# A change to a kernel

A Trainium2 kernel in raw Bass. Each change is traced through the code before it is run; then its result is given, and at the end why.

## The inputs

From the reference program:

~~~python
kernel_name = 'mk_gnn_preln_d2_gnn_r8_14eea4'
~~~

The reference program's inputs, by name, type and shape:

~~~text
x: float32 [12500, 32]
src: int32 [400000]
dst: int32 [400000]
edge_attr_32: float32 [400000, 32]
edge_attr_4: float32 [400000, 4]
edge_weight: float32 [400000]
L1_gnn_W1: float32 [32, 64]
L1_gnn_b1: float32 [64]
L1_gnn_W2: float32 [64, 256]
L1_gnn_b2: float32 [256]
L1_gnn_si_w0: float32 [8, 8]
L1_gnn_si_w1: float32 [8, 8]
~~~

## The kernel

This version passes the check below. Parts that the changes do not touch are left out, as marked.

~~~python
from contextlib import ExitStack
import concourse.bass as bass
from concourse import mybir
P = 128
G = 5
SUP = G * P
HALF = SUP // 2
WIN = 32
R0 = 6
R1 = 6
MUL = 8
D = 4 * MUL
HID = 64
BLK = MUL * MUL
WN = 4 * BLK
PC = 5 * MUL
C110 = 3 ** -0.5
PEG = 3
BATCH = 3
GB = 8
GT = G - 1
JG = 4
EPS = 1e-5
# ... lines 24 to 26 left out
ALU = mybir.AluOpType
ACT = mybir.ActivationFunctionType
AX = mybir.AxisListType.X
def largest_divisor(n, most):
    return max(k for k in range(1, most + 1) if n % k == 0)
def gnn_two_layers(nc, x, src_t, src_pe, dst_flat, dst_t, ew_t, ft_sh, w1_2, b1_2, w2_2, si_mat, iota,
                   rows, ident, stacked, b2_2, marks, out):
    N = x.shape[0]
    T = src_t.shape[1]
    S = T // G
    NP = largest_divisor(N, 125)
    J = N // NP
    GR = J // JG
    GU = largest_divisor(GR, 5)
    CH = GR // GU
    SPP = largest_divisor(S, 125)
    SK = S // SPP
    NWIN = -(-N // WIN)
    AW = NWIN * WIN + WIN
    NC = -(-N // (GB * P))
    KD = NC * GB * D
    assert NC * D <= 512
    assert J % JG == 0 and S // R0 >= 2 and GU >= 2
    def on_pe(r):
        return r % 2 == 0
    def nth(b, r, k=0):
        return (b - 1) * (R1 // 2) + (r + k) // 2
    def arrivals(b, r):
        return 16 * (G + b * (GT if on_pe(r) else G))
    def uses(r):
        return S // R0 + (1 if r < S % R0 else 0)
    def before(b, r, ring, k):
        return b + (r - k) // ring, (r - k) % ring
    with ExitStack() as ctx:
        def sb(name, shape, dt=F32):
            return ctx.enter_context(nc.sbuf_tensor(name, shape, dt))
        def psum(name, shape):
            return ctx.enter_context(nc.psum_tensor(name, shape, F32))
        def sem(name):
            return ctx.enter_context(nc.semaphore(name))
        def sems(name, ring):
            return [sem(f"{name}{r}") for r in range(ring)]
        h0_dram = nc.dram_tensor("h0_table", [N, D], F32).ap()
        h1_dram = nc.dram_tensor("h1_table", [N, D], F32).ap()
        base_dram = nc.dram_tensor("base_table", [S], I32).ap()
        key_dram = nc.dram_tensor("key_table", [S, 1, P], F32).ap()
        span_dram = nc.dram_tensor("span_table", [S], I32).ap()
        w_ps = psum("w_ps", [P, 2, 3, 512])
        hp_ps = psum("hp_ps", [P, 512])
        sc_ps = psum("sc_ps", [P, 512])
        wts_ps = [w_ps[:, q].rearrange("p k n -> p (k n)")[:, 0:G * WN].rearrange("p (g n) -> p g n", g=G)
                  for q in range(2)]
        sums_ps = sc_ps[:, 0:MUL * PC]
        sums_i = sums_ps.rearrange("p (i c) -> p i c", i=MUL)
        total1_ps = [w_ps[0:D, q, 2, 384:384 + WIN] for q in range(2)]
        fold_ps = w_ps[:].rearrange("p q k n -> p (q k) n")
        total0_ps = [fold_ps[0:D, PEG + q, 0:WIN] for q in range(2)]
        hidden_ps = [w_ps[:, q, 1:3, 0:HALF // 2] for q in range(2)]
        iota_ps = sc_ps[:, MUL * PC:MUL * PC + WIN]
        rows_ps = sc_ps[:, MUL * PC + WIN:MUL * PC + WIN + GB]
        acc = sb("acc", [D, AW])
        x_sb = sb("x_sb", [NP, J * D])
        big = sb("big", [P, max(J * D, KD)])
        st_sum, st_neg, st_var = (sb(n, [NP, J]) for n in ("st_sum", "st_neg", "st_var"))
        st_eps, st_std, st_inv = (sb(n, [NP, J]) for n in ("st_eps", "st_std", "st_inv"))
        stage_flat = sb("stage", [P, max(GU * NP, 3 * KD // 2)])
        squares = sb("squares", [P, J * D])
        stage = stage_flat[:, 0:GU * NP].rearrange("p (k n) -> p k n", k=GU)
        feat = sb("feat", [P, max(GU, 2 * BATCH), JG * D])
        prod_flat = sb("prod", [P, 3 * G * MUL * PC])
        idx_all = sb("idx_all", [P, T], I32)
        ew_all = squares[:, 0:T]
        dst_sb = prod_flat[0:SPP, 0:SK * SUP].bitcast(I32)
        key_part = prod_flat[0:SPP, SK * SUP:SK * (SUP + P)].bitcast(I32)
        key_low = prod_flat[0:SPP, SK * (SUP + P):SK * (SUP + 2 * P)]
        rel_sb = sb("rel_sb", [P, T])
# ... lines 103 to 106 left out
        least_i, span_i = sb("least_i", [SPP, SK], I32), sb("span_i", [SPP, SK], I32)
        iota_sb = sb("iota_sb", [P, WIN])
        rows_sb = sb("rows_sb", [P, GB])
        wide_dst, wide_near = sb("wide_dst", [P, G]), sb("wide_near", [P, G])
        id_sb = sb("id_sb", [P, P])
        stacked_sb = sb("stacked_sb", [P, WIN])
        reduced_sb = sb("reduced_sb", [P, 2, MUL, 4])
        one_sb = sb("one_sb", [P, 1])
        w1_sb = sb("w1_sb", [P, P])
        b1_sb = sb("b1_sb", [P, 1])
        w2_sb = sb("w2_sb", [P, WN])
        b2_sb, b2_rest = sb("b2_sb", [P, 2 * WN]), sb("b2_rest", [P, 2, 2 * WN])
        marks_sb = sb("marks_sb", [P, 3])
# ... lines 120 to 129 left out
        scalars = sb("scalars", [P, 2, G, MUL])
        near = sb("near", [P, G, WIN])
        vsh = sb("vsh", [P, G, MUL, 3])
        p011 = sb("p011", [P, G, MUL, MUL])
        t011 = sb("t011", [P, G, MUL])
        prod = prod_flat[:].rearrange("p (t g i c) -> p t g i c", t=3, g=G, i=MUL)
        tail = sb("tail", [P, G, 3 * MUL])
        parts = stage_flat[:, 0:3 * KD // 2].bitcast(BF16).rearrange("p (t c b d) -> p t c b d", t=3, c=NC, b=GB)
        flat_parts = parts.rearrange("p t c b d -> p t (c b d)")
        table = big[:, 0:KD]
        table_halves = [slice(0, KD // 2), slice(KD // 2, KD)]
        pick = [prod[:, t].rearrange("p g i c -> p (g i c)")[:, 0:GB * P // 2].bitcast(BF16).rearrange(
            "p (b e) -> p b e", b=GB) for t in range(PEG)]
# ... lines 143 to 157 left out
        cleared, ones_set = sem("cleared"), sem("ones_set")
# ... lines 159 to 176 left out
            sem(n) for n in ("pick1_ready", "picked1", "group1_step", "selected1"))
        idx1_ready, z1_in, ft_in = (sems(n, R1) for n in ("idx1_ready", "z1_in", "ft_in"))
        hidpre_ready, hid_ready, wts_ready, wts_used = (
            sem(n) for n in ("hidpre_ready", "hid_ready", "wts_ready", "wts_used"))
        scalars_ready, coef_ready, hot1_ready, near_ready = (
            sem(n) for n in ("scalars_ready", "coef_ready", "hot1_ready", "near_ready"))
        prod_step, msg1_ready, sum1_ready, sum1_reduced, acc1_done = (
            sem(n) for n in ("prod_step", "msg1_ready", "sum1_ready", "sum1_reduced", "acc1_done"))
        def supertiles(eng, ring, body, lag=0, written_out=0):
            full = S // ring - written_out
            for s in range(ring):
                body(0, s, s)
            with eng.Fori(1, full) as b:
                for r in range(ring):
                    body(b, r, None)
            for s in range(full * ring, S + lag):
                body(s // ring, s % ring, s)
        def groups(eng, body):
            for k in range(GU):
                body(k, k, True, 0)
            if GR > GU:
                with eng.Fori(1, GR // GU) as g:
                    for k in range(GU):
                        body(g * GU + k, k, False, g)
        assert JG * D == P and G == 5 and 4 * WN == 1024
        def stage_columns(op, n, k, js, staged):
            for j in js:
                col = acc[:, 0:N].rearrange("r (p j) -> r j p", p=NP)[:, bass.ds(n * JG + j, 1), :]
                last = op(stage[j * D:(j + 1) * D, k:k + 1], col)
            last.then_inc(staged, 1)
# ... lines 207 to 210 left out
        wide_partial, wide_reduced = sem("wide_partial"), sem("wide_reduced")
        def if_wide(eng):
            eng.wait_ge(span_ready, 1)
            return eng.If(eng.value_load(span_max[0:1, 0:1], min_val=0, max_val=N - 1) >= WIN)
        block = ctx.enter_context(nc.Block())
        @block.sync
        def _(sp):
# ... lines 218 to 226 left out
            def store_features(turn, dram):
                for c in range(CH):
                    sp.wait_ge(h_ready, turn * CH + c + 1)
                    cols = slice(c * J // CH * D, (c + 1) * J // CH * D)
                    sp.dma_start(dram.rearrange("(p j) d -> p (j d)", p=NP)[:, cols], big[0:NP, cols]).then_inc(h_out, 16)
# ... lines 232 to 236 left out
            def load_blocks(rows, first, last):
                return sp.dma_start(table[:, first * D:last * D].rearrange("a (k d) -> a k d", d=D),
                                    rows[first * P:last * P].rearrange("(k a) d -> a k d", a=P))
            def load_last_block(rows):
                whole = N // P
                return sp.dma_start(table[0:N - whole * P, whole * D:(whole + 1) * D], rows[whole * P:N])
# ... lines 243 to 245 left out
                def load_piece(q):
                    load_blocks(h0_dram, cuts[q], cuts[q + 1]).then_inc(table_in, 16)
# ... lines 248 to 263 left out
            def load_keys(b, r, s):
                n, count = b * R0 + r, BATCH if s is None else min(BATCH, S - s)
                if s is None or s >= R0:
                    sp.wait_ge(pick_ready, n - R0 + BATCH)
                    sp.nop(nofuse=True)
                sp.dma_start(key[:, r:r + count, :],
                             key_dram[bass.ds(n, count)].rearrange("s a e -> a s e").to_broadcast([P, count, P])
                             ).then_inc(keys_in[r // BATCH], 16)
            def load0(b, r, s):
                if s == 0:
                    sp.wait_ge(key_out, 16)
                if r % BATCH == 0:
                    load_keys(b, r, s)
                if s == R0 - 1:
                    load_tables()
                    sp.dma_start(idx_all[:, rest_cols], src_t[:, rest_cols]).then_inc(idx_in[1], 16)
                    sp.dma_start(ew_all[:, rest_cols], ew_t[:, rest_cols]).then_inc(ew_in[1], 16)
            supertiles(sp, R0, load0)
            def wide_loads(layer, loads):
                with if_wide(sp):
                    with sp.Fori(0, S) as n:
                        sp.wait_ge(wide_free[layer], n + 1)
                        sp.dma_start(idx[:, 0, :], src_t[:, bass.ds(n * G, G)]).then_inc(wide_in[layer], 16)
                        for to, of in loads:
                            sp.dma_start(to, of[n]).then_inc(wide_in[layer], 16)
                    sp.wait_ge(wide_free[layer], S + 1)
            wide_loads(0, [])
            store_features(1, h1_dram)
            def load1(b, r, s):
                n = b * R1 + r
                if s is None or s >= R1:
                    sp.wait_ge(hidpre_ready, n - R1 + 1)
                    sp.nop(nofuse=True)
                    sp.wait_ge(msg1_ready, n - R1 + 1)
                    sp.nop(nofuse=True)
                sp.dma_start(ft_sh_sb[:, r, :], ft_sh[n]).then_inc(ft_in[r], 16)
                def load_keys1(first, count):
                    sp.dma_start(key1[:, 0:count, :], key_dram[bass.ds(first, count, 2)].rearrange("s a e -> a s e")
                                 .to_broadcast([P, count, P])).then_inc(keys1_in, 16)
                if s == R1 - 1:
                    sp.wait_ge(turned, GR)
# ... lines 305 to 322 left out
            sp.wait_ge(res_out, 16 * CH)
        @block.gpsimd
        def _(pool):
            pool.memset(acc[:], 0.0).then_inc(cleared, 1)
            pool.memset(one_sb[:], 1.0).then_inc(ones_set, 1)
            pool.memset(ones_sb[:], 1.0).then_inc(ones_set, 1)
            def gathers(ring, rows, idx_ready, z_in, used, tiles_of):
                def gather(b, r, s):
                    n = b * ring + r
                    pool.wait_ge(idx_ready[r], b + 1)
                    if s is None or s >= ring:
                        pool.nop(nofuse=True)
                        pool.wait_ge(used, n - ring + 1)
                    pool.nop(nofuse=True)
                    for u in range(tiles_of(r, s)):
                        pool.indirect_dma_start(
                            z[:, r, u, :], None, rows,
                            bass.IndirectOffsetOnAxis(ap=idx[:, r, u:u + 1], axis=0)).then_inc(z_in[r], 16)
                return gather
            pool.wait_ge(ones_set, 2)
            pool.nop(nofuse=True)
            pool.wait_ge(h_out, 16 * CH)
            pool.memset(table[:, N // P * D:KD], 0.0).then_inc(table_padded, 1)
            supertiles(pool, R0, gathers(R0, h0_dram, idx0_ready, z0_in, sum0_ready, lambda r, s: GT))
            def wide_gathers(layer, rows, loads):
                with if_wide(pool):
                    with pool.Fori(0, S) as n:
                        pool.wait_ge(wide_in[layer], (n + 1) * 16 * loads)
                        pool.nop(nofuse=True)
                        for u in range(G):
                            pool.indirect_dma_start(
                                z[:, 0, u, :], None, rows,
                                bass.IndirectOffsetOnAxis(ap=idx[:, 0, u:u + 1], axis=0)).then_inc(wide_z[layer], 16)
            wide_gathers(0, h0_dram, 1)
            def pool_stages(layer):
                pool.wait_ge((acc0_done, acc1_done)[layer], S)
                with if_wide(pool):
                    pool.wait_ge(wide_free[layer], S + 1)
                def stage_share(n, k, first, g):
                    if not first:
                        pool.wait_ge(folded[layer], n - GU + 1)
                        pool.nop(nofuse=True)
                    stage_columns(pool.tensor_copy, n, k, (3,), pool_staged[layer])
                groups(pool, stage_share)
            pool_stages(0)
            pool.wait_ge(folded[0], GR)
            pool.wait_ge(h_out, 32 * CH)
            pool.nop(nofuse=True)
            def tiles1(r, s):
                return GT if on_pe(r) and (s is None or s >= R1) else G
# ... lines 373 to 376 left out
        def _(act):
# ... lines 378 to 386 left out
            def copy_indices(n, r, ready):
                nc.scalar.activation(idx[:, r, :], idx_all[:, bass.ds(n * G, G)], ACT.Copy).then_inc(ready[r], 1)
# ... lines 389 to 419 left out
            def act_stages(staged, folded):
                def stage_share(n, k, first, g):
                    if not first:
                        act.wait_ge(folded, n - GU + 1)
                        act.nop(nofuse=True)
                    stage_columns(lambda to, of: nc.scalar.activation(to, of, ACT.Copy), n, k, (0, 1, 2), staged)
                groups(act, stage_share)
# ... lines 427 to 439 left out
            def copy_turned(n, k):
                act.wait_ge(turned, n + 1)
                nc.scalar.activation(stage[:, k], fold_ps[:, k, 0:NP], ACT.Copy
                                     ).then_inc(turned_copied, 1)
            def si_copies(n, k, first, g):
                stage_feat(n, k, first, g)
                if not first or k >= 1:
                    copy_turned(n - 1, (k - 1) % GU)
            groups(act, si_copies)
            copy_turned(GR - 1, GU - 1)
            def relu_hidden(q):
                return nc.scalar.activation(hid[:, q].rearrange("p (h e) -> p h e", h=2), hidden_ps[q], ACT.Relu, bias=b1_sb[:])
            def scale_rows(n, r, q, selection=lambda: None):
                selection()
                nc.scalar.activation(scalars[:, q], z[:, r].rearrange("p g (i c) -> p g i c", c=4)[:, :, :, 0], ACT.Copy
                                     ).then_inc(scalars_ready, 1)
                for u in range(G):
                    last = nc.scalar.activation(coef[:, q, u, :, 1:5], z[:, r, u, :].rearrange("p (i c) -> p i c", c=4),
                                                ACT.Copy, scale=sh_sb[:, r, u, 0:1])
                last.then_inc(coef_ready, 1)
            def relu(b, r, s):
                n = b * R1 + r
                if s is None or s < S:
                    if s == 0:
                        act.wait_ge(ones_set, 2)
                    act.wait_ge(hidpre_ready, n + 1)
                    if s is None or s >= 2:
                        act.wait_ge(wts_ready, n - 1)
                    relu_hidden(r % 2).then_inc(hid_ready, 1)
                if s == 0:
                    return
                bv, v = before(b, r, R1, 1)
                if s is None or s >= 2:
                    act.wait_ge(hot1_ready, n - 1)
                for u in range(G):
                    last = nc.scalar.activation(near[:, u, :], iota_sb[:], ACT.Abs, scale=-1.0,
                                                bias=rel_sb[:, bass.ds((n - 1) * G + u, 1)])
                last.then_inc(near_ready, 1)
                act.wait_ge(z1_in[v], arrivals(bv, v))
                act.wait_ge(ft_in[v], (bv + 1) * 16)
                if s is None or s >= 3:
                    act.wait_ge(wts_used, n - 2)
                def row_selected():
                    if on_pe(v) and (s is None or s > R1):
                        act.wait_ge(selected1, nth(bv, v) + 1)
# ... lines 485 to 490 left out
                    act.wait_ge(table1_in, 16 * (1 + (N % P > 0)))
                if s in (1, 2):
                    for h, half in enumerate(table_halves):
                        if s == 2:
                            act.wait_ge(split1_dve, h + 1)
                        nc.scalar.activation(flat_parts[:, s - 1, half], table[:, half], ACT.Copy).then_inc(split1_act, 1)
            supertiles(act, R1, relu, lag=1, written_out=1)
            act.wait_ge(acc1_done, S)
            with if_wide(act):
                with act.Fori(0, S) as n:
                    act.wait_ge(hidpre_ready, n + S + 1)
                    act.nop(nofuse=True)
                    relu_hidden(0).then_inc(hid_ready, 1)
# ... lines 504 to 511 left out
        def _(pe):
# ... lines 513 to 536 left out
            def wide_sums(layer, before, sums):
                with if_wide(pe):
                    with pe.Fori(0, S) as n:
                        before(n)
                        with pe.Fori(0, NWIN) as w:
                            pe.wait_ge(wide_hot[layer], n * NWIN + w + 1)
                            pe.nop(nofuse=True)
                            sums(n * NWIN + w).then_inc(wide_sum[layer], 1)
            def wide_sums0(turn):
                for u in range(G):
                    mm = pe.matmul(total0_ps[0], z[:, 0, u, :], onehot[:, 0, u, :],
                                   start=(u == 0), stop=(u == G - 1))
                return mm
            wide_sums(0, lambda n: None, wide_sums0)
            pe.wait_ge(const_in, 16 * 10)
            def folds(layer):
                def fold(n, k, first, g):
                    pe.wait_ge(act_staged[layer], n + 1)
                    pe.wait_ge(pool_staged[layer], n + 1)
                    if not first:
                        pe.wait_ge(added[layer], n - GU + 1)
                    pe.matmul(fold_ps[0:NP, k, 0:P], stage[:, k], id_sb[:], start=True, stop=True
                              ).then_inc(folded[layer], 1)
                groups(pe, fold)
            folds(0)
            pe.wait_ge(si_scaled, 1)
            pe.wait_ge(ones_set, 2)
            def self_interaction(n, k):
                pe.wait_ge(turned_copied, n + 1)
                pe.matmul(fold_ps[0:NP, k, P:2 * P], stage[:, k], si_sb[:],
                          start=True, stop=True).then_inc(si_done, 1)
            def turn(n, k, first, g):
                pe.wait_ge(feat_staged, n + 1)
                if first:
                    pe.wait_ge(added[0], GR)
                else:
                    pe.wait_ge(si_added, n - GU + 1)
                pe.transpose(fold_ps[:, k, 0:NP], feat[0:NP, k], id_sb[0:NP, 0:NP]).then_inc(turned, 1)
                if not first or k >= 1:
                    self_interaction(n - 1, (k - 1) % GU)
            groups(pe, turn)
            self_interaction(GR - 1, GU - 1)
            def hidden(r, q):
                for h in range(2):
                    rows = slice(h * HID, (h + 1) * HID)
                    mm = pe.matmul(hidden_ps[q][:, h], w1_sb[rows, :], ft_sb[rows, r, :], start=True, stop=True)
                return mm
            def weights(q):
                for k, cols in enumerate((2 * WN, 2 * WN, WN)):
                    rows = slice(32 * k, 32 * k + 3)
                    pe.matmul(w_ps[:, q, k, 0:cols], ones_sb[rows, :], b2_rows[rows, 0:cols], start=True, stop=False)
                for j in range(2):
                    for k in range(2):
                        half = slice(k * HID, (k + 1) * HID)
                        pe.matmul(w_ps[:, q, k, j * WN:(j + 1) * WN], hid[half, q, j * P:(j + 1) * P], w2_sb[half, :],
                                  start=False, stop=(j == 1))
                for k in range(2):
                    half = slice(k * HID, (k + 1) * HID)
                    mm = pe.matmul(w_ps[half, q, 2, 0:WN], hid[half, q, 2 * P:HALF], w2_sb[half, :], start=False, stop=True)
                return mm
            def window_sums(r, v):
                quarter = MUL * PC // 4
                def columns(u):
                    return prod[:, v, u].rearrange("p i c -> p (i c)")
                def part(k):
                    return slice(k * WIN, (k + 1) * WIN)
                for u in range(G - 1):
                    pe.matmul(sums_ps[part(u), :], onehot[:, r, u, :], columns(u), start=True, stop=False)
                for k in range(4):
                    cols = slice(k * quarter, (k + 1) * quarter)
                    mm = pe.matmul(sums_ps[part(k), cols], onehot[:, r, G - 1, :], columns(G - 1)[:, cols],
                                   start=False, stop=True)
                return mm
            def fold_sums(k, q):
                return pe.matmul(total1_ps[q], reduced_sb[:, k].rearrange("p o c -> p (o c)"), stacked_sb[:],
                                 start=True, stop=True)
            def edge_layer(b, r, s):
                n = b * R1 + r
                q = r % 2
                if s == 0:
                    pe.wait_ge(si_added, GR)
                    pe.wait_ge(bias_ready, 1)
                if s is None or 2 <= s <= S + 1:
                    pe.wait_ge(wts_used, n - 1)
                elif s >= S + 2:
                    pe.wait_ge(acc1_done, n - 5)
                if s is None or s < S:
                    pe.wait_ge(ft_in[r], (b + 1) * 16)
                    hidden(r, q).then_inc(hidpre_ready, 1)
                def half_gather():
                    ahead = 2 if on_pe(r) else 3
                    i, t = nth(b, r, ahead), (r + ahead) // 2 % PEG
                    if s == 3:
                        pe.wait_ge(split1_dve, 4)
                    if not on_pe(r):
                        pe.wait_ge(pick1_ready, i + 1)
                        if s is None or s > 3:
                            pe.wait_ge(group1_step, i * 3)
                    for blk in range(GB // 2, GB) if on_pe(r) else range(GB // 2):
                        for p in range(3):
                            mm = pe.matmul(picked_ps, pick1[t][:, blk, :], parts[:, p, :, blk, :],
                                           start=(blk == 0 and p == 0), stop=(blk == GB - 1 and p == 2))
                    if on_pe(r):
                        mm.then_inc(picked1, 1)
                def edge_sums():
                    v = (r - 3) % R1
                    pe.wait_ge(msg1_ready, n - 2)
                    pe.wait_ge(hot1_ready, n - 2)
                    if s is None or s >= 4:
                        pe.wait_ge(sum1_reduced, n - 3)
                    window_sums(v, v % 3).then_inc(sum1_ready, 1)
                gathers_half = s is None or R1 <= s + (2 if on_pe(r) else 3) < S
                if gathers_half and s != 3:
                    half_gather()
                if s is None or 3 <= s <= S + 2:
                    edge_sums()
                if gathers_half and s == 3:
                    half_gather()
                if s is None or s < S:
                    pe.wait_ge(hid_ready, n + 1)
                if s is None or s >= 4:
                    pe.wait_ge(sum1_reduced, n - 3)
                    total = fold_sums(q, q)
                if s is None or s < S:
                    weights(q).then_inc(wts_ready, 1)
                else:
                    total.then_inc(wts_ready, 1)
            supertiles(pe, R1, edge_layer, lag=4, written_out=1)
            def wide_weights(n):
                pe.wait_ge(wide_in[1], (n + 1) * 32)
                pe.nop(nofuse=True)
                hidden(0, 0).then_inc(hidpre_ready, 1)
                pe.wait_ge(hid_ready, n + S + 1)
                pe.nop(nofuse=True)
                weights(0).then_inc(wts_ready, 1)
            def wide_sums1(turn):
                window_sums(0, 0).then_inc(wide_partial, 1)
                pe.wait_ge(wide_reduced, turn + 1)
                pe.nop(nofuse=True)
                return fold_sums(0, 0)
# ... lines 677 to 679 left out
        def _(dve):
            def view(t):
                return t[0:NP, 0:J * D].rearrange("p (j d) -> p j d", d=D)
            def centre(of, first, count, step, ready, at):
                def columns(t):
                    return view(t)[:, bass.ds(first, count), :]
                def column_stats(t):
                    return t[:, bass.ds(first, count)]
                dve.wait_ge(ready, at)
                nc.vector.tensor_reduce(column_stats(st_sum), columns(of), AX, ALU.add).then_inc(norm_step, 1)
                dve.wait_ge(norm_step, step + 1)
                nc.vector.tensor_scalar(column_stats(st_neg), column_stats(st_sum), -1.0 / D, None, ALU.mult
                                        ).then_inc(norm_step, 1)
# ... lines 693 to 755 left out
            def tile_columns(t, n):
                return t[:, bass.ds(n * G, G)]
            def one_hots(n, r, slots):
                return nc.vector.tensor_tensor(
                    onehot[:, r], slots.unsqueeze(1).to_broadcast([P, G, WIN]),
                    tile_columns(rel_sb, n).unsqueeze(2).to_broadcast([P, G, WIN]), ALU.is_equal)
            def first_column(n):
                return dve.value_load(base_row[0:1, bass.ds(n, 1)], min_val=0, max_val=N - 1)
            def take_sums(n, s, base, done, total_ps):
                if s is None or s >= 1:
                    dve.wait_ge(done, n)
                at = acc[:, bass.ds(base, WIN)]
                nc.vector.tensor_tensor(at, at, total_ps, ALU.add).then_inc(done, 1)
            def make_pick(n, b, r, s):
                k = r % PEG
                dve.wait_ge(keys_in[r // BATCH], (b + 1) * 16)
                if s is None or s >= PEG:
                    dve.wait_ge(picked, n - PEG + 1)
                nc.vector.tensor_tensor(pick[k], rows_ps.unsqueeze(2).to_broadcast([P, GB, P]),
                                        key[:, r].unsqueeze(1).to_broadcast([P, GB, P]), ALU.is_equal
                                        ).then_inc(pick_ready, 1)
# ... lines 777 to 810 left out
            def wide_supertiles(layer, before, last_add, total_ps, between=lambda turn: None):
                free, stepped, hot, summed = wide_free[layer], wide_step[layer], wide_hot[layer], wide_sum[layer]
                added = wide_added[layer]
                with if_wide(dve):
                    dve.wait_ge(last_add, S)
                    dve.nop(nofuse=True)
                    dve.engine_nop().then_inc(free, 1)
                    with dve.Fori(0, S) as n:
                        dve.wait_ge(wide_z[layer], (n + 1) * 16 * G)
                        dve.nop(nofuse=True)
                        before(n)
                        rel = tile_columns(rel_sb, n)
                        nc.vector.tensor_scalar(wide_near[:], rel, float(WIN), float(2 * AW), ALU.is_lt, ALU.mult
                                                ).then_inc(stepped, 1)
                        nc.vector.tensor_tensor(wide_dst[:], rel, base_bc[:, bass.ds(n, 1)].to_broadcast([P, G]),
                                                ALU.add).then_inc(stepped, 1)
                        dve.wait_ge(stepped, n * 3 + 2)
                        nc.vector.tensor_tensor(wide_dst[:], wide_dst[:], wide_near[:], ALU.add).then_inc(stepped, 1)
                        dve.wait_ge(stepped, n * 3 + 3)
                        dve.nop(nofuse=True)
                        with dve.Fori(0, NWIN) as w:
                            turn = n * NWIN + w
                            nc.vector.tensor_tensor(
                                onehot[:, 0], iota_sb[:].unsqueeze(1).to_broadcast([P, G, WIN]),
                                wide_dst[:].unsqueeze(2).to_broadcast([P, G, WIN]), ALU.is_equal).then_inc(hot, 1)
                            between(turn)
                            dve.wait_ge(summed, turn + 1)
                            dve.nop(nofuse=True)
                            nc.vector.tensor_scalar(wide_dst[:], wide_dst[:], float(-WIN), None, ALU.add
                                                    ).then_inc(added, 1)
                            at = acc[:, bass.ds(w * WIN, WIN)]
                            nc.vector.tensor_tensor(at, at, total_ps, ALU.add).then_inc(added, 1)
                            dve.wait_ge(added, turn * 2 + 2)
                            dve.nop(nofuse=True)
                        dve.engine_nop().then_inc(free, 1)
            def wide_messages0(n):
                nc.vector.tensor_tensor(z[:, 0], z[:, 0], tile_columns(ew_all, n).unsqueeze(2).to_broadcast([P, G, D]),
                                        ALU.mult)
            wide_supertiles(0, wide_messages0, acc0_done, total0_ps[0])
            def group_columns(t, n):
                return t[0:NP, bass.ds(n * JG * D, JG * D)]
            def add_folded(layer, to, n, k):
                dve.wait_ge(folded[layer], n + 1)
                nc.vector.tensor_tensor(group_columns(to, n), group_columns(x_sb, n), fold_ps[0:NP, k, 0:JG * D],
                                        ALU.add).then_inc(added[layer], 1)
            def add0(n, k, first, g):
                add_folded(0, squares, n, k)
                if k == GU - 1:
                    centre(squares, g * (GU * JG), GU * JG, g * 4 + 4, added[0], n + 1)
            groups(dve, add0)
            normalise(1, 4 * (1 + CH))
            def add_si(n, k, first, g):
                dve.wait_ge(si_done, n + 1)
                nc.vector.tensor_tensor(group_columns(x_sb, n), group_columns(x_sb, n), fold_ps[0:NP, k, P:P + JG * D],
                                        ALU.add).then_inc(si_added, 1)
            groups(dve, add_si)
            STEPS = 5
            def reduce_sums(k):
                nc.vector.tensor_reduce(reduced_sb[:, k, :, 0],
                                        sums_i[:, :, 0:2 * MUL].rearrange("p i (b o) -> p o i b", b=2),
                                        mybir.AxisListType.XY, ALU.add)
                return nc.vector.tensor_reduce(reduced_sb[:, k, :, 1:4].rearrange("p o m -> p m o"),
                                               sums_i[:, :, 2 * MUL:PC].rearrange("p i (m o) -> p m o i", m=3),
                                               AX, ALU.add)
            def products(n, r, q, v, ready, take, gathered, reduce):
                def step(i):
                    dve.wait_ge(prod_step, n * STEPS + i)
                wts = w_ps[:, q].rearrange("p k n -> p (k n)")[:, 0:G * WN].rearrange("p (e c) -> p e c", c=4 * MUL)
                cf = coef[:, q].rearrange("p g i c -> p (g i) c")
# ... lines 880 to 882 left out
                nc.vector.tensor_tensor(vsh[:], z_g[:, :, :, 1:4], sh1.unsqueeze(2).to_broadcast([P, G, MUL, 3]),
                                        ALU.mult).then_inc(prod_step, 1)
                step(1)
                nc.vector.tensor_reduce(cf[:, :, 0], vsh[:].rearrange("p g i m -> p (g i) m"), AX, ALU.add
                                        ).then_inc(prod_step, 1)
                dve.wait_ge(scalars_ready, n + 1)
                dve.wait_ge(wts_ready, ready)
                nc.vector.tensor_tensor(p011[:], wts[:, :, 2 * MUL:3 * MUL].rearrange("p (g o) i -> p g o i", g=G),
                                        scalars[:, q].unsqueeze(2).to_broadcast([P, G, MUL, MUL]), ALU.mult
                                        ).then_inc(prod_step, 1)
                take()
                dve.wait_ge(coef_ready, n + 1)
                nc.vector.tensor_tensor(pr[:, :, 2 * MUL:PC].rearrange("p e (m o) -> p e m o", m=3),
                                        wts[:, :, 3 * MUL:4 * MUL].unsqueeze(2).to_broadcast([P, G * MUL, 3, MUL]),
                                        cf[:, :, 2:5].unsqueeze(3).to_broadcast([P, G * MUL, 3, MUL]), ALU.mult)
                step(2)
                nc.vector.tensor_tensor(pr[:, :, 0:2 * MUL].rearrange("p e (b o) -> p e b o", b=2),
                                        wts[:, :, 0:2 * MUL].rearrange("p e (b o) -> p e b o", b=2),
                                        cf[:, :, 0:2].unsqueeze(3).to_broadcast([P, G * MUL, 2, MUL]), ALU.mult
                                        ).then_inc(wts_used, 1)
                gathered()
                step(3)
                nc.vector.tensor_reduce(t011[:], p011[:], AX, ALU.add
                                        ).then_inc(prod_step, 1)
                reduce()
                step(4)
                nc.vector.tensor_tensor(tail[:].rearrange("p g (m o) -> p g m o", m=3),
                                        t011[:].unsqueeze(2).to_broadcast([P, G, 3, MUL]),
                                        sh1.unsqueeze(3).to_broadcast([P, G, 3, MUL]), ALU.mult).then_inc(prod_step, 1)
                step(5)
                dve.wait_ge(wts_used, n + 1)
                first_rows = prod[:, v, :, 0, 2 * MUL:PC]
                nc.vector.tensor_tensor(first_rows, first_rows, tail[:], ALU.add).then_inc(msg1_ready, 1)
            def make_pick1(b, r, s):
                t = r // 2
                dve.wait_ge(keys1_in, (b + 1) * 16)
                if s is None or s >= R1:
                    dve.wait_ge(picked1, nth(b, r) + 1)
                nc.vector.tensor_tensor(pick1[t], rows_ps.unsqueeze(2).to_broadcast([P, GB, P]),
                                        key1[:, t].unsqueeze(1).to_broadcast([P, GB, P]), ALU.is_equal
                                        ).then_inc(pick1_ready, 1)
# ... lines 924 to 936 left out
                dve.wait_ge(group1_step, done + 3)
                nc.vector.tensor_reduce(z[:, v, GT, :], group1_prod, AX, ALU.add
                                        ).then_inc(selected1, 1)
            def layer1(b, r, s):
                n = b * R1 + r
                q = r % 2
                base = first_column(n - 4) if s is None or s >= 4 else None
                def take():
                    if base is not None:
                        take_sums(n - 4, None if s is None else s - 4, base, acc1_done, total1_ps[q])
                def reduce():
                    if s is None or 2 <= s <= S + 1:
                        dve.wait_ge(sum1_ready, n - 1)
                        reduce_sums(q).then_inc(sum1_reduced, 1)
                def gathered():
                    if on_pe(r) and (s is None or s < S - R1):
                        if s is None or s >= 2:
                            dve.wait_ge(sum1_ready, n - 1)
                        make_pick1(b, r, s)
                    if not on_pe(r) and (s is None or R1 <= s + 3 < S):
                        select_group1(b, r)
                if s in (2, 3):
                    for h, half in enumerate(table_halves):
                        dve.wait_ge(split1_act, (s - 2) * 2 + h + 1)
                        rest = flat_parts[:, 2, half] if s == 3 else table[:, half]
                        nc.vector.tensor_tensor(rest, table[:, half], flat_parts[:, s - 2, half], ALU.subtract
                                                ).then_inc(split1_dve, 1)
                if s is None or s < S:
                    dve.wait_ge(z1_in[r], arrivals(b, r))
                    if on_pe(r) and (s is None or s >= R1):
                        dve.wait_ge(selected1, nth(b, r) + 1)
                    dve.wait_ge(ft_in[r], (b + 1) * 16)
                    products(n, r, q, r % 3, n + 1, take, gathered, reduce)
                else:
                    dve.wait_ge(wts_ready, n + 1)
                    take()
                    reduce()
            supertiles(dve, R1, layer1, lag=4, written_out=1)
            def wide_messages1(n):
                dve.wait_ge(wide_in[1], (n + 1) * 32)
                products(n + S, 0, 0, 0, n + S + 5, lambda: None, lambda: None, lambda: None)
            def wide_reduce(turn):
                dve.wait_ge(wide_partial, turn + 1)
                dve.nop(nofuse=True)
                reduce_sums(0).then_inc(wide_reduced, 1)
            wide_supertiles(1, wide_messages1, acc1_done, total1_ps[0], wide_reduce)
            groups(dve, lambda n, k, first, g: add_folded(1, x_sb, n, k))
def kernel(**inputs):
    import numpy as np
    import concourse.bacc as bacc
    from concourse.bass_utils import run_bass_kernel_spmd
    a = {k: np.ascontiguousarray(v) for k, v in inputs.items()}
    N, E = a["x"].shape[0], a["src"].shape[0]
    S = E // SUP
    assert S * SUP == E
    w1 = a["L1_gnn_W1"]
    w1_2 = np.zeros((2, 2 * D, P), w1.dtype)
    w1_2[:, :D, :HID], w1_2[:, D:2 * D, HID:] = w1, w1
    b1_2 = np.concatenate([a["L1_gnn_b1"], a["L1_gnn_b1"]])[:, None]
    def by_input(t):
        by_block = t.reshape(-1, 4, MUL, MUL)[:, [3, 0, 1, 2]]
        by_block[:, 2] = by_block[:, 2].swapaxes(1, 2).copy()
        return by_block.transpose(0, 2, 1, 3).reshape(-1, WN)
    w2_2 = np.tile(by_input(a["L1_gnn_W2"]), (2, 1))
    b2_2 = np.tile(by_input(a["L1_gnn_b2"]), (P, 2))
    marks = (np.arange(P)[:, None] % 32 == np.arange(3)).astype(np.float32)
    si_mat = np.zeros((JG, D, JG, D), w1.dtype)
    for j in range(JG):
        si_mat[j, 0::4, j, 0::4] = a["L1_gnn_si_w0"]
        for m in range(3):
            si_mat[j, 1 + m::4, j, 1 + m::4] = a["L1_gnn_si_w1"]
    alpha = 0.25
    stacked = np.tile(alpha * np.eye(WIN, dtype=np.float32), (P // WIN, 1))
    order = np.concatenate([np.arange(MUL)[:, None], MUL + np.arange(3 * MUL).reshape(MUL, 3)], axis=1).reshape(D)
    ft = a["edge_attr_32"].reshape(S, 2 * G, P // 2, D)[:, [0, 1, 2, 3, 8, 4, 5, 6, 7, 9]].reshape(
        S, 2, 2, HALF // 2, D).transpose(0, 2, 1, 4, 3).reshape(S, 4 * D, HALF // 2)
    arrays = {
        "x": a["x"][:, order],
        "src_t": a["src"].reshape(S * G, P).T,
        "src_pe": a["src"].reshape(S, G, P)[:, G - 1],
        "dst_flat": a["dst"],
        "dst_t": a["dst"].reshape(S * G, P).T,
        "ew_t": a["edge_weight"].reshape(S * G, P).T,
        "ft_sh": np.concatenate([ft, a["edge_attr_4"].reshape(S, G, P, 4).transpose(0, 2, 1, 3).reshape(S, P, G * 4)], axis=2),
        "w1_2": w1_2.reshape(4 * D, P), "b1_2": b1_2, "w2_2": w2_2, "si_mat": si_mat.reshape(JG * D, JG * D),
        "iota": np.tile(np.arange(WIN, dtype=np.float32), (P, 1)),
        "rows": np.arange(GB * P, dtype=np.float32).reshape(GB, P).T,
        "ident": np.eye(P, dtype=np.float32),
        "stacked": stacked, "b2_2": b2_2, "marks": marks,
    }
    nc = bacc.Bacc("TRN2", target_bir_lowering=False, num_devices=1)
    sent, args = {}, []
    for name, v in arrays.items():
        v = np.ascontiguousarray(v)
        sent[f"in_{name}"] = v
        args.append(nc.dram_tensor(f"in_{name}", v.shape, mybir.dt.from_np(v.dtype), kind="ExternalInput").ap())
    args.append(nc.dram_tensor("out_0", (N, D), F32, kind="ExternalOutput").ap())
    gnn_two_layers(nc, *args)
    r = run_bass_kernel_spmd(nc, [sent], core_ids=[0])
    return r.results[0]["out_0"][:, np.argsort(order)]
~~~

## The check

Each version is built for the chip and then run in the instruction-level simulator with its race detector on. The run must end, and the outputs must be finite and agree with the reference within bounds. A version can fail by a data race, a semaphore race, a deadlock, NaN or inf, wrong values, a read of memory that it has not written, or a refusal by the build. The simulator fills memory that was never written with NaN and refuses most reads of bytes that still belong to an earlier tile. The race detector takes semaphore waits and drains, with what follows from them, as order. Queue order serves between TensorE's matmuls and transposes, except in the row-tile case below; on another engine it does not order a compute instruction's write after an earlier compute instruction's read, whatever the distance. It also counts as data races, when nothing orders them, two engines on one PSUM bank and 32-partition quadrant, reads included; two matmuls from different row tiles of one tiling mode into one bank and quadrant; and two Pool instructions in which different Q7 cores both read or both write the same 16 partitions, the cores being counted from each operand's start partition. A wait on an engine's compute instruction covers its earlier compute instructions. Most reads of SBUF or PSUM bytes last written under another tensor's name are refused, padding included.

## Change 1, to the kernel above

~~~diff
--- before.py
+++ after.py
@@ -14,6 +14,7 @@
 BLK = MUL * MUL
 WN = 4 * BLK
 PC = 5 * MUL
+ROW = PC + 3
 C110 = 3 ** -0.5
 PEG = 3
 BATCH = 3
@@ -76,14 +77,14 @@
         sc_ps = psum("sc_ps", [P, 512])
         wts_ps = [w_ps[:, q].rearrange("p k n -> p (k n)")[:, 0:G * WN].rearrange("p (g n) -> p g n", g=G)
                   for q in range(2)]
-        sums_ps = sc_ps[:, 0:MUL * PC]
+        sums_ps = sc_ps[:, 0:MUL * ROW]
         sums_i = sums_ps.rearrange("p (i c) -> p i c", i=MUL)
         total1_ps = [w_ps[0:D, q, 2, 384:384 + WIN] for q in range(2)]
         fold_ps = w_ps[:].rearrange("p q k n -> p (q k) n")
         total0_ps = [fold_ps[0:D, PEG + q, 0:WIN] for q in range(2)]
         hidden_ps = [w_ps[:, q, 1:3, 0:HALF // 2] for q in range(2)]
-        iota_ps = sc_ps[:, MUL * PC:MUL * PC + WIN]
-        rows_ps = sc_ps[:, MUL * PC + WIN:MUL * PC + WIN + GB]
+        iota_ps = sc_ps[:, MUL * ROW:MUL * ROW + WIN]
+        rows_ps = sc_ps[:, MUL * ROW + WIN:MUL * ROW + WIN + GB]
         acc = sb("acc", [D, AW])
         x_sb = sb("x_sb", [NP, J * D])
         big = sb("big", [P, max(J * D, KD)])
@@ -93,7 +94,7 @@
         squares = sb("squares", [P, J * D])
         stage = stage_flat[:, 0:GU * NP].rearrange("p (k n) -> p k n", k=GU)
         feat = sb("feat", [P, max(GU, 2 * BATCH), JG * D])
-        prod_flat = sb("prod", [P, 3 * G * MUL * PC])
+        prod_flat = sb("prod", [P, 3 * G * MUL * ROW])
         idx_all = sb("idx_all", [P, T], I32)
         ew_all = squares[:, 0:T]
         dst_sb = prod_flat[0:SPP, 0:SK * SUP].bitcast(I32)
@@ -110,7 +111,7 @@
         wide_dst, wide_near = sb("wide_dst", [P, G]), sb("wide_near", [P, G])
         id_sb = sb("id_sb", [P, P])
         stacked_sb = sb("stacked_sb", [P, WIN])
-        reduced_sb = sb("reduced_sb", [P, 2, MUL, 4])
+        reduced_sb, tail_sums = sb("reduced_sb", [P, 2, MUL, 4]), sb("tail_sums", [P, 2, MUL, 4])
         one_sb = sb("one_sb", [P, 1])
         w1_sb = sb("w1_sb", [P, P])
         b1_sb = sb("b1_sb", [P, 1])
@@ -133,7 +134,6 @@
         p011 = sb("p011", [P, G, MUL, MUL])
         t011 = sb("t011", [P, G, MUL])
         prod = prod_flat[:].rearrange("p (t g i c) -> p t g i c", t=3, g=G, i=MUL)
-        tail = sb("tail", [P, G, 3 * MUL])
         parts = stage_flat[:, 0:3 * KD // 2].bitcast(BF16).rearrange("p (t c b d) -> p t c b d", t=3, c=NC, b=GB)
         flat_parts = parts.rearrange("p t c b d -> p t (c b d)")
         table = big[:, 0:KD]
@@ -180,8 +180,8 @@
             sem(n) for n in ("hidpre_ready", "hid_ready", "wts_ready", "wts_used"))
         scalars_ready, coef_ready, hot1_ready, near_ready = (
             sem(n) for n in ("scalars_ready", "coef_ready", "hot1_ready", "near_ready"))
-        prod_step, msg1_ready, sum1_ready, sum1_reduced, acc1_done = (
-            sem(n) for n in ("prod_step", "msg1_ready", "sum1_ready", "sum1_reduced", "acc1_done"))
+        prod_step, msg1_ready, sum1_ready, sum1_reduced, tail_copied, acc1_done = (
+            sem(n) for n in ("prod_step", "msg1_ready", "sum1_ready", "sum1_reduced", "tail_copied", "acc1_done"))
         def supertiles(eng, ring, body, lag=0, written_out=0):
             full = S // ring - written_out
             for s in range(ring):
@@ -326,6 +326,7 @@
             pool.memset(acc[:], 0.0).then_inc(cleared, 1)
             pool.memset(one_sb[:], 1.0).then_inc(ones_set, 1)
             pool.memset(ones_sb[:], 1.0).then_inc(ones_set, 1)
+            pool.memset(tail_sums[:], 0.0).then_inc(ones_set, 1)
             def gathers(ring, rows, idx_ready, z_in, used, tiles_of):
                 def gather(b, r, s):
                     n = b * ring + r
@@ -339,7 +340,7 @@
                             z[:, r, u, :], None, rows,
                             bass.IndirectOffsetOnAxis(ap=idx[:, r, u:u + 1], axis=0)).then_inc(z_in[r], 16)
                 return gather
-            pool.wait_ge(ones_set, 2)
+            pool.wait_ge(ones_set, 3)
             pool.nop(nofuse=True)
             pool.wait_ge(h_out, 16 * CH)
             pool.memset(table[:, N // P * D:KD], 0.0).then_inc(table_padded, 1)
@@ -461,12 +462,15 @@
                 n = b * R1 + r
                 if s is None or s < S:
                     if s == 0:
-                        act.wait_ge(ones_set, 2)
+                        act.wait_ge(ones_set, 3)
                     act.wait_ge(hidpre_ready, n + 1)
                     if s is None or s >= 2:
                         act.wait_ge(wts_ready, n - 1)
                     relu_hidden(r % 2).then_inc(hid_ready, 1)
-                if s == 0:
+                if s is None or s >= 4:
+                    act.wait_ge(sum1_ready, n - 3)
+                    nc.scalar.activation(tail_sums[:, r % 2, :, 1:4], sums_i[:, :, PC:ROW], ACT.Copy).then_inc(tail_copied, 1)
+                if s is not None and not 1 <= s <= S:
                     return
                 bv, v = before(b, r, R1, 1)
                 if s is None or s >= 2:
@@ -494,7 +498,7 @@
                         if s == 2:
                             act.wait_ge(split1_dve, h + 1)
                         nc.scalar.activation(flat_parts[:, s - 1, half], table[:, half], ACT.Copy).then_inc(split1_act, 1)
-            supertiles(act, R1, relu, lag=1, written_out=1)
+            supertiles(act, R1, relu, lag=4, written_out=1)
             act.wait_ge(acc1_done, S)
             with if_wide(act):
                 with act.Fori(0, S) as n:
@@ -560,7 +564,7 @@
                 groups(pe, fold)
             folds(0)
             pe.wait_ge(si_scaled, 1)
-            pe.wait_ge(ones_set, 2)
+            pe.wait_ge(ones_set, 3)
             def self_interaction(n, k):
                 pe.wait_ge(turned_copied, n + 1)
                 pe.matmul(fold_ps[0:NP, k, P:2 * P], stage[:, k], si_sb[:],
@@ -595,7 +599,7 @@
                     mm = pe.matmul(w_ps[half, q, 2, 0:WN], hid[half, q, 2 * P:HALF], w2_sb[half, :], start=False, stop=True)
                 return mm
             def window_sums(r, v):
-                quarter = MUL * PC // 4
+                quarter = MUL * ROW // 4
                 def columns(u):
                     return prod[:, v, u].rearrange("p i c -> p (i c)")
                 def part(k):
@@ -608,8 +612,10 @@
                                    start=False, stop=True)
                 return mm
             def fold_sums(k, q):
-                return pe.matmul(total1_ps[q], reduced_sb[:, k].rearrange("p o c -> p (o c)"), stacked_sb[:],
-                                 start=True, stop=True)
+                pe.matmul(total1_ps[q], reduced_sb[:, k].rearrange("p o c -> p (o c)"), stacked_sb[:],
+                          start=True, stop=False)
+                return pe.matmul(total1_ps[q], tail_sums[:, k].rearrange("p o c -> p (o c)"), stacked_sb[:],
+                                 start=False, stop=True)
             def edge_layer(b, r, s):
                 n = b * R1 + r
                 q = r % 2
@@ -644,6 +650,7 @@
                     pe.wait_ge(hot1_ready, n - 2)
                     if s is None or s >= 4:
                         pe.wait_ge(sum1_reduced, n - 3)
+                        pe.wait_ge(tail_copied, n - 3)
                     window_sums(v, v % 3).then_inc(sum1_ready, 1)
                 gathers_half = s is None or R1 <= s + (2 if on_pe(r) else 3) < S
                 if gathers_half and s != 3:
@@ -656,6 +663,7 @@
                     pe.wait_ge(hid_ready, n + 1)
                 if s is None or s >= 4:
                     pe.wait_ge(sum1_reduced, n - 3)
+                    pe.wait_ge(tail_copied, n - 3)
                     total = fold_sums(q, q)
                 if s is None or s < S:
                     weights(q).then_inc(wts_ready, 1)
@@ -864,7 +872,7 @@
                 nc.vector.tensor_tensor(group_columns(x_sb, n), group_columns(x_sb, n), fold_ps[0:NP, k, P:P + JG * D],
                                         ALU.add).then_inc(si_added, 1)
             groups(dve, add_si)
-            STEPS = 5
+            STEPS = 4
             def reduce_sums(k):
                 nc.vector.tensor_reduce(reduced_sb[:, k, :, 0],
                                         sums_i[:, :, 0:2 * MUL].rearrange("p i (b o) -> p o i b", b=2),
@@ -890,11 +898,11 @@
                 nc.vector.tensor_tensor(p011[:], wts[:, :, 2 * MUL:3 * MUL].rearrange("p (g o) i -> p g o i", g=G),
                                         scalars[:, q].unsqueeze(2).to_broadcast([P, G, MUL, MUL]), ALU.mult
                                         ).then_inc(prod_step, 1)
-                take()
                 dve.wait_ge(coef_ready, n + 1)
                 nc.vector.tensor_tensor(pr[:, :, 2 * MUL:PC].rearrange("p e (m o) -> p e m o", m=3),
                                         wts[:, :, 3 * MUL:4 * MUL].unsqueeze(2).to_broadcast([P, G * MUL, 3, MUL]),
                                         cf[:, :, 2:5].unsqueeze(3).to_broadcast([P, G * MUL, 3, MUL]), ALU.mult)
+                take()
                 step(2)
                 nc.vector.tensor_tensor(pr[:, :, 0:2 * MUL].rearrange("p e (b o) -> p e b o", b=2),
                                         wts[:, :, 0:2 * MUL].rearrange("p e (b o) -> p e b o", b=2),
@@ -906,13 +914,8 @@
                                         ).then_inc(prod_step, 1)
                 reduce()
                 step(4)
-                nc.vector.tensor_tensor(tail[:].rearrange("p g (m o) -> p g m o", m=3),
-                                        t011[:].unsqueeze(2).to_broadcast([P, G, 3, MUL]),
-                                        sh1.unsqueeze(3).to_broadcast([P, G, 3, MUL]), ALU.mult).then_inc(prod_step, 1)
-                step(5)
-                dve.wait_ge(wts_used, n + 1)
-                first_rows = prod[:, v, :, 0, 2 * MUL:PC]
-                nc.vector.tensor_tensor(first_rows, first_rows, tail[:], ALU.add).then_inc(msg1_ready, 1)
+                nc.vector.tensor_tensor(prod[:, v, :, :, PC:ROW], t011[:].unsqueeze(3).to_broadcast([P, G, MUL, 3]),
+                                        sh1.unsqueeze(2).to_broadcast([P, G, MUL, 3]), ALU.mult).then_inc(msg1_ready, 1)
             def make_pick1(b, r, s):
                 t = r // 2
                 dve.wait_ge(keys1_in, (b + 1) * 16)
@@ -940,10 +943,9 @@
             def layer1(b, r, s):
                 n = b * R1 + r
                 q = r % 2
-                base = first_column(n - 4) if s is None or s >= 4 else None
                 def take():
-                    if base is not None:
-                        take_sums(n - 4, None if s is None else s - 4, base, acc1_done, total1_ps[q])
+                    if s is None or s >= 4:
+                        take_sums(n - 4, None if s is None else s - 4, first_column(n - 4), acc1_done, total1_ps[q])
                 def reduce():
                     if s is None or 2 <= s <= S + 1:
                         dve.wait_ge(sum1_ready, n - 1)
@@ -978,7 +980,8 @@
             def wide_reduce(turn):
                 dve.wait_ge(wide_partial, turn + 1)
                 dve.nop(nofuse=True)
-                reduce_sums(0).then_inc(wide_reduced, 1)
+                reduce_sums(0)
+                nc.vector.tensor_copy(tail_sums[:, 0, :, 1:4], sums_i[:, :, PC:ROW]).then_inc(wide_reduced, 1)
             wide_supertiles(1, wide_messages1, acc1_done, total1_ps[0], wide_reduce)
             groups(dve, lambda n, k, first, g: add_folded(1, x_sb, n, k))
 def kernel(**inputs):
~~~

### Trace

1. Hunks in order.
- `ROW = PC + 3`, so 43 against `PC` 40.
- `sums_ps` becomes `sc_ps[:, 0:344]`. `iota_ps` moves to 344:376 and `rows_ps` to 376:384, all in the one bank of `sc_ps`.
- `prod_flat` grows from 4800 to 5160 floats. `tail_sums` is new and `tail` goes. The semaphore `tail_copied` is new.
- Pool gains a memset of `tail_sums`, and the `ones_set` waits go from 2 to 3 on Pool, ACT and PE.
- ACT `relu` gains a wait on `sum1_ready` and a copy of `sums_i[:, :, PC:ROW]`. Its early return changes, and its lag goes from 1 to 4.
- PE: `quarter` is 86, `fold_sums` has two matmuls, and there are two waits on `tail_copied`.
- DVE: `STEPS = 4`, `take()` is moved, and the tail product is written into `prod[..., PC:ROW]` with `msg1_ready`. `first_column` moves into `take`, and `wide_reduce` gains a copy.

2. Do the shapes and space hold? 344 + 32 + 8 = 384 columns, below the 512 fp32 of a bank. `pick` needs 512 floats out of 5*8*43 = 1720. The quarters are 4 * 86 = 344. Net SBUF growth is 1440 bytes for `prod` plus 256 for `tail_sums`, less 480 for `tail`, about 1.2 KB per partition, which is small.

3. Is the arithmetic kept? The old tail was `t011[g,o] * sh1[g,m]`, added in row i = 0, columns (m o), and summed over i. The new code puts it at row o, column 40 + m. After the window sums, `sums_i[:, o, 40 + m]` goes to `tail_sums[:, k, o, 1 + m]`, the layout of `reduced_sb[:, k, o, 1 + m]`. Column 0 stays at the memset's 0. `fold_sums` adds both with the same `stacked_sb`, start then no start, with no other matmul between, so the second accumulates. The values agree.

4. Are all new bytes written before they are read? `prod[..., PC:ROW]` is written for every g, i and m before `msg1_ready`, and PE waits on `msg1_ready` n-2 before reading tile n-3. `tail_sums` is cleared before ACT's first write by `act.wait_ge(ones_set, 3)` at s = 0, and PE has its own wait for 3. Closed.

5. Do the step counts match? The increments of `prod_step` per tile are vsh, the `cf` reduce, p011 and t011: 4. `step(4)` therefore waits for n*4+4, the t011 reduce. The next tile's t011 write against the last product's read of t011: `step(1)` of tile n+1 waits on its vsh, issued after that product, and a wait covers earlier instructions. Ordered.

6. Does the moved `take()` still protect `total1_ps[q]`? It runs after `wts_ready` n+1 and before the instruction that increments `wts_used` to n+1. PE turn n+2 waits for `wts_used` n+1 before `hidden` writes bank (q, 2). The value load runs on the same engine with the same index. For s >= S nothing changed but where the load sits. This move holds.

7. Can the new waits deadlock? PE turn n issues `hidden` (`hidpre_ready` n+1), then `edge_sums` waits `tail_copied` n-3. ACT turn n needs `hidpre_ready` n+1, `wts_ready` n-1 (PE turn n-2) and `sum1_ready` n-3 (PE turn n-1), all earlier on PE. At s = 4: `hidpre_ready` 5, `wts_ready` 3, `sum1_ready` 1, then `tail_copied` 1. At the last turn S+3 ACT waits `sum1_ready` S, given at PE turn S+2, and `tail_copied` reaches S. ACT's tail body now runs for s in 1..S, as before with lag 1. No cycle.

8. Is the write to `tail_sums[:, q]` ordered after the fold that read it? The fold at PE turn n-2 precedes `window_sums` of turn n-1, whose increment ACT awaits as `sum1_ready` n-3. This also covers s >= S, where the `wts_ready` wait is absent.

9. Who else touches the bank of `sc_ps` while ACT copies? The copy at ACT turn n reads tile n-4's sums. PE's next `window_sums` waits for `tail_copied` n-3, so PE is kept apart on both sides. DVE reads the same bank in `reduce_sums`: at DVE turn n-2, `dve.wait_ge(sum1_ready, n - 3)` in that turn's terms, then two reduces over `sums_i`. Both engines start from the same increment.

10. Does some other wait put one before the other? First instance, tile 0: DVE turn 2 waits `sum1_ready` 1 and reduces, and ACT turn 4 waits `sum1_ready` 1 and copies. ACT also awaits `hidpre_ready` 5. PE turn 4 issues that `hidden` after `wts_used` 3, which DVE turn 2 increments before `gathered()`, `step(3)`, t011 and `reduce()`. So `wts_used` does not cover the reduce. `wts_ready` 3 comes from PE turn 2. PE's wait for `sum1_reduced` 1 stands in `edge_sums` of turn 4, after `hidden`, and ACT's `hidpre_ready` does not include it. ACT has no wait on `sum1_reduced`, `prod_step` or `msg1_ready` in the printed lines. DVE turn 2 has no wait on `tail_copied`.

11. Could the left-out lines of `relu` order them? At ACT turn 3 they prepare tile 2, and DVE turn 2 waits `coef_ready` 3 from that turn before its reduce. Anything before that increment cannot await the reduce. The lines around 485-490 are not fully printed, but the printed ones after it concern the table split at s = 1 and 2.

12. A middle trip, n = 20: DVE turn 18 reduces tile 16 after `sum1_ready` 17, and ACT turn 20 copies tile 16 after `sum1_ready` 17. `hidpre_ready` 21 needs only `wts_used` 19, ahead of turn 18's reduce. `make_pick1` at DVE turn 18 also reads `rows_ps` in this bank after `sum1_ready` 17, equally unordered with the copy. In the drain turns ACT has even fewer waits: at s = S only `sum1_ready` S-3. All 128 partitions are read by both, so every quadrant is shared. The Trainium skill's PSUM page states that a ScalarE read with a VectorE read on one bank and quadrant raises the collision, disjoint columns included.

13. In `wide_reduce` the DVE does the copy itself, and `wide_reduced` on it covers the reduces before it, so that path adds no second engine.

14. Weighing: values, counts, progress and bytes written hold. The fault is ACT's copy out of `sc_ps` beside DVE's `reduce_sums` and `make_pick1` reads of the same bank, first at ACT turn 4 against DVE turn 2, repeated for every tile. The forecast is a PSUM bank conflict reported by the race detector.

Verdict before the run: it fails with a data race (chance of passing: 7 in 100).

### Result

The version failed with a data race.

~~~text
PsumBankConflict: PSUM bank conflict (core 0): DVE READ(sc_ps) and the earlier Activation READ(sc_ps) both use PSUM bank 7, partitions 0-31, and nothing orders them: the earlier instruction is Activation instruction #3956 and engine DVE is only synchronized with Activation instructions through #3952.
Prior Instruction I-2041 : ACT Activation wait:S[sum1_ready]>=2 out=[dt.float32@tail_sums_set+33:[[64, 128], [4, 8], [1, 3]]] in=[dt.float32@sc_ps_set+40:[[512, 128], [43, 8], [1, 3]], 0, 1, 0] func=ActivationFunctionType.Copy  update:S[tail_copied]++1
Current Instruction I-5414 : DVE TensorReduce wait:S[sum1_ready]>=2 out=[dt.float32@reduced_sb_set+32:[[64, 128], [4, 8]]] in=[dt.float32@sc_ps_set:[[512, 128], [1, 8], [43, 8], [8, 2]]] op=AluOpType.add axis=AxisListType.XY 
~~~

## Trying a fix

Step 10 found it. The message shows tile 1: Activation I-2041 and DVE I-5414 both wait for `sum1_ready` 2, then read `sc_ps`, bank 7. A repair can order ACT's copy after `reduce_sums` and the earlier `make_pick1`; `sum1_reduced` does both, and `tail_copied` already guards the next window.

~~~diff
--- before.py
+++ after.py
@@ -469,5 +469,5 @@
                     relu_hidden(r % 2).then_inc(hid_ready, 1)
                 if s is None or s >= 4:
-                    act.wait_ge(sum1_ready, n - 3)
+                    act.wait_ge(sum1_reduced, n - 3)
                     nc.scalar.activation(tail_sums[:, r % 2, :, 1:4], sums_i[:, :, PC:ROW], ACT.Copy).then_inc(tail_copied, 1)
                 if s is not None and not 1 <= s <= S:
~~~

ACT turn n now copies after DVE turn n-2 has finished reading the bank. DVE's next read needs `sum1_ready` n-2, which PE gives only after `tail_copied` n-3. That DVE turn needs `coef_ready` n-1 from ACT turn n-1, so no cycle forms; the last count, S, is reached. The fold and window orders follow through DVE's own wait. The remaining risk is a left-out reader of the bank or a hidden second fault, which seems small. Chance of passing: 85 in 100.

The patched version passed the check.

The run bears out the cause and shows no second fault; the patched version was not run on a chip. The patch cures the fault and gives up the overlap of ACT's copy with DVE's reads. ACT's `near` work now also stands behind that wait; wait and copy together could stand after `near_ready`. In the forecast, "That DVE turn" holds for turn n-2, not for the turn of "DVE's next read".

## Why change 1 failed

The rule that decides: on one PSUM bank and quadrant two engines need an order even when both only read and their columns differ. It comes from the check and from the Trainium skill's PSUM page. Before the change DVE alone read the window sums, and PE's wait on `sum1_reduced` kept the two apart.

A chip can be harmed too, when the two reads overlap in time: the skill page measured overlapping ScalarE and VectorE reads of one bank and quadrant as `PSUM_COLLISION` with mostly wrong data.

The trace in hindsight. Steps 9, 10 and 12 found the cause: one increment releasing two readers of one bank. Step 12's middle trip is sound.

Step 10 is false in "First instance, tile 0", and step 14 in "first at ACT turn 4 against DVE turn 2, repeated for every tile". PE turn 3 runs `pe.wait_ge(split1_dve, 4)`, and DVE gives that increment in turn 3, after tile 0's reduce. PE then issues the `hidden` behind `hidpre_ready` 5, so tile 0 is ordered. Tile 1 is first, as the message shows.

Step 9 misquotes `dve.wait_ge(sum1_ready, n - 3)`: the code has `n - 1`, worth n-3 in turn n-2.

Step 11 reasoned around left-out lines of `relu` for tile 0 only. The message settles tile 1.

To carry over. When a change gives a second engine a read of a PSUM bank and quadrant, check that waits, direct or through other engines, put one read after the other's completion, not merely both after the shared producer, and trace one-off startup waits before naming the first unordered tile.
